# A change to a kernel

A Trainium2 kernel in raw Bass. Each change is traced through the code before it is run; then its result is given, and at the end why.

## The inputs

From the reference program:

~~~python
kernel_name = 'mk_gps_d1_gnn_r8_932bf4'
~~~

The reference program's inputs, by name, type and shape:

~~~text
x: float32 [6250, 256]
src: int32 [106250]
dst: int32 [106250]
edge_weight: float32 [106250]
L0_gnn_W1: float32 [256, 256]
L0_gnn_b1: float32 [256]
L0_gnn_W2: float32 [256, 256]
L0_gnn_b2: float32 [256]
L0_mix_Wqkv: float32 [256, 768]
L0_mix_Wout: float32 [256, 256]
L0_mix_gamma: float32 [256]
L0_ffn_Wr: float32 [256, 8]
L0_ffn_br: float32 [8]
L0_ffn_ln_g: float32 [8, 256]
L0_ffn_ln_b: float32 [8, 256]
L0_ffn_W1: float32 [8, 256, 1024]
L0_ffn_b1: float32 [8, 1024]
L0_ffn_W2: float32 [8, 1024, 256]
L0_ffn_b2: float32 [8, 256]
~~~

## The kernel

This version passes the check below. Parts that the changes do not touch are left out, as marked.

~~~python
import concourse.bass as bass
from concourse import mybir
from contextlib import ExitStack
F32 = mybir.dt.float32
F16 = mybir.dt.float16
I32 = mybir.dt.int32
U32 = mybir.dt.uint32
ALU = mybir.AluOpType
ACT = mybir.ActivationFunctionType
X = mybir.AxisListType.X
P = 128
N = 6250
D = 256
# ... lines 14 to 19 stand in the diff
PER_IT = 2 * HALF
# ... lines 21 to 31 stand in the diff
HC = H // P
CAP = NT * P + P
ROW = D + 4
NODE_CHAIN = 33
M_CHAIN = 2
SLOT_TILES = 2 * (-(-(2 * N // P + NEXP) // 2))
WSCALE = 64.0
def program(nc, x, src, dst, edge_weight, gnn_W1, gnn_b1, gnn_W2, gnn_b2, Wqkv, Wout, gamma,
            Wr, br, ln_g, ln_b, ffn_W1, ffn_b1, ffn_W2, ffn_b2, out):
    xn_table = nc.dram_tensor("xn_table", (N, D), F32, kind="Internal").ap()
    slots = nc.dram_tensor("slots", (NEXP * CAP + P, ROW), F32, kind="Internal").ap()
    with ExitStack() as ctx:
        base = ctx.enter_context(nc.sbuf_tensor("base", [P, NEXP], F32))
        pid = ctx.enter_context(nc.sbuf_tensor("pid", [P, 1], F32))
        ident = ctx.enter_context(nc.sbuf_tensor("ident", [P, P], F32))
        padrow = ctx.enter_context(nc.sbuf_tensor("padrow", [P, ROW], F32))
        banks = [ctx.enter_context(nc.psum_tensor(f"bank{i}", [P, 512], F32)) for i in range(8)]
        with ExitStack() as part:
            nodes_and_edges(nc, part, banks, base, pid, ident, padrow, xn_table, slots, x, src, dst, edge_weight,
                            gnn_W1, gnn_b1, gnn_W2, gnn_b2, Wqkv, Wout, gamma, Wr, br, out)
        with ExitStack() as part:
            experts(nc, part, banks, base, pid, ident, padrow, slots, ln_g, ln_b, ffn_W1, ffn_b1, ffn_W2, ffn_b2, out)
class Chain:
    def __init__(self, eng, sem, start=0):
        self.eng, self.sem, self.start, self.n = eng, sem, start, 0
    def did(self, ins):
        ins.then_inc(self.sem, 1)
        self.n += 1
    def __call__(self, ins):
        self.did(ins)
        self.eng.wait_ge(self.sem, self.start + self.n)
def nodes_and_edges(nc, part, banks, base, pid, ident, padrow, xn_table, slots, x, src, dst, edge_weight,
                    gnn_W1, gnn_b1, gnn_W2, gnn_b2, Wqkv, Wout, gamma, Wr, br, out):
    def sb(name, shape, dt=F32):
        return part.enter_context(nc.sbuf_tensor(name, shape, dt))
    def sem(name):
        return part.enter_context(nc.semaphore(name))
    acc_flat = sb("acc", [P, KC * ACCN])
    acc = acc_flat[:, :].rearrange("p (c n) -> p c n", c=KC)
    xall = acc_flat[:, 0:NT * D].rearrange("p (t d) -> p t d", d=D)
    st6 = sb("st6", [P, NT, 6])
    mean = sb("mean", [P, NT])
    rstd = sb("rstd", [P, NT])
    tmp49 = sb("tmp49", [P, NT])
# ... lines 76 to 79 left out
    kmax = sb("kmax", [P, KC])
    e_raw = sb("e_raw", [P, EB, P], I32)
    s_raw = sb("s_raw", [P, EB, P], I32)
    e_blk = sb("e_blk", [P, EB, P])
# ... lines 84 to 98 stand in the diff
    hot = [sb(f"hot{h}", [P, HALF, W]) for h in range(2)]
    gidx = sb("gidx", [P, 1], I32)
    gdw = sb("gdw", [P, 2])
    ghot = sb("ghot", [P, P])
    iota = sb("iota", [P, P])
# ... lines 104 to 158 left out
    slot = sb("slot", [P, 2], I32)
    tok = sb("tok", [P, 1])
    psE = [banks[0], banks[1]]
    psT = banks[2]
# ... lines 163 to 165 left out
    s_x = [sem(f"s_xload{g}") for g in range(7)]
    s_w = sem("s_w")
    s_e = sem("s_e")
    s_gp = sem("s_gp")
# ... lines 170 to 175 stand in the diff
    s_stored = sem("s_stored")
    s_xsTp = sem("s_xsTp")
    s_xsT = sem("s_xsT")
    s_kT = sem("s_kT")
    s_km = sem("s_km")
    s_wt = sem("s_wt")
    s_wtc = sem("s_wtc")
    s_nk = sem("s_nk")
# ... lines 184 to 189 stand in the diff
    s_table = sem("s_table")
    s_idx = sem("s_idx")
    s_got = [[sem(f"s_got{h}_{k}") for k in range(HALF)] for h in range(2)]
    s_mult = sem("s_mult")
    s_added = sem("s_added")
    s_ch = sem("s_ch")
# ... lines 196 to 237 left out
    NW = 14
    NCONST = 8
    def rows_of(t):
        return LAST if isinstance(t, int) and t == FULL else P
# ... lines 242 to 247 stand in the diff
        for g in range(6):
            sp.dma_start(xall[:, 8 * g:8 * g + 8, :],
                         x[8 * g * P:8 * (g + 1) * P, :].rearrange("(t p) d -> p t d", p=P)).then_inc(s_x[g], 16)
        sp.wait_ge(s_const, 3)
        sp.dma_start(xall[0:LAST, FULL, :], x[FULL * P:N, :]).then_inc(s_x[6], 16)
        with sp.Fori(0, 6) as g:
            for h in range(2):
                sp.wait_ge(s_xs, 2 * g + h + 1)
                sp.dma_start(xn_table[bass.ds((2 * g + h) * 4 * P, 4 * P), :].rearrange("(t p) d -> p t d", p=P),
# ... lines 257 to 260 left out
        sp.dma_start(xn_table[FULL * P:N, :], xs[0:LAST, 0, 0, :]).then_inc(s_tab[0], 16)
        sp.wait_ge(s_tab[0], 16 * 7)
        sp.dma_start(out[N:N + P, :], zeros[:, 0:D]).then_inc(s_out, 16)
        sp.sem_inc(s_table, 1)
        def context_load(t, c):
            rows = rows_of(t)
            sp.wait_ge(s_cT, t + 1)
            sp.dma_start(xin[0:rows, c % 2, :], xn_table[bass.ds(t * P, rows), :]).then_inc(s_cl[c % 2], 16)
        def node_load(t):
            rows = rows_of(t)
            sp.wait_ge(s_nT, t + 1)
            sp.dma_start(xn_in[0:rows, :], xn_table[bass.ds(t * P, rows), :]).then_inc(s_nl, 16)
            sp.wait_ge(s_x2free, t + 1)
            sp.dma_start(x_in[0:rows, :], x[bass.ds(t * P, rows), :]).then_inc(s_nlx, 16)
        def node_store(t):
            rows = rows_of(t)
            sp.wait_ge(s_x2, t + 1)
            sp.dma_start(out[bass.ds(t * P, rows), :], x2[0:rows, :]).then_inc(s_out, 16)
        with sp.Fori(0, CTX_IT) as i:
            for c in range(CTX):
                context_load(i * CTX + c, c)
        context_load(FULL, 0)
        with sp.Fori(0, FULL) as t:
            node_load(t)
            node_store(t)
        node_load(FULL)
        node_store(FULL)
        sp.wait_ge(s_out, 16 * NT + 16)
    @block.gpsimd
    def _(pool):
        def diagonal(buf, op, fill, pattern, mult, base_=0):
            return pool.affine_select(out=buf, in_=buf, compare_op=op, fill=fill, base=base_, pattern=pattern,
                                      channel_multiplier=mult)
        pool.memset(ident[:, :], 0.0).then_inc(s_gp, 1)
        pool.memset(tri[:, :], 1.0).then_inc(s_gp, 1)
        pool.iota(iota[:, :], pattern=[[1, P]], base=0, channel_multiplier=0,
                  allow_small_or_imprecise_dtypes=True).then_inc(s_gp, 1)
        pool.iota(pid[:, :], pattern=[[0, 1]], base=0, channel_multiplier=1,
                  allow_small_or_imprecise_dtypes=True).then_inc(s_gp, 1)
        pool.iota(iota8[:, :], pattern=[[1, NEXP]], base=0, channel_multiplier=0,
                  allow_small_or_imprecise_dtypes=True).then_inc(s_gp, 1)
        pool.iota(base[:, :], pattern=[[CAP, NEXP]], base=0, channel_multiplier=0,
                  allow_small_or_imprecise_dtypes=True).then_inc(s_gp, 1)
        pool.iota(floor_[:, :], pattern=[[P, EB]], base=0, channel_multiplier=1,
# ... lines 305 to 313 stand in the diff
            pool.dma_start(slots[NEXP * CAP + k * P // 2:NEXP * CAP + (k + 1) * P // 2, :], padrow[r, :]).then_inc(s_sc[k], 16)
        pool.wait_ge(s_flag, 1)
        pool.wait_ge(s_table, 1)
        bad = pool.value_load(flag[0:1, 0:1], min_val=0, max_val=1)
        with pool.If(bad):
            with pool.Fori(0, ET) as t:
                pool.wait_ge(s_gi, t + 1)
                pool.sem_inc(s_hold, 1)
                pool.indirect_dma_start(out=got[0][:, 0, :], out_offset=None, in_=xn_table[:, :],
                                        in_offset=bass.IndirectOffsetOnAxis(ap=gidx[:, 0:1], axis=0)).then_inc(s_gg, 16)
        def gathers(i, h):
            pool.wait_ge(s_idx, 2 * i + h + 1)
            pool.sem_inc(s_hold, 1)
            for k in range(HALF):
                pool.indirect_dma_start(out=got[h][:, k, :], out_offset=None, in_=xn_table[:, :],
                                        in_offset=bass.IndirectOffsetOnAxis(ap=idx[h][:, k:k + 1], axis=0)
                                        ).then_inc(s_got[h][k], 16)
        def scatters(t):
            rows = rows_of(t)
            pool.wait_ge(s_slot, t + 2)
            pool.sem_inc(s_hold, 1)
# ... lines 335 to 360 stand in the diff
        act.dma_start(wraw[:, 0, :, :], two(gnn_W1)).then_inc(s_w, 16)
        act.dma_start(wraw[:, 1, :, :], two(gnn_W2)).then_inc(s_w, 16)
        act.dma_start(wout[:, :, :], two(Wout)).then_inc(s_w, 16)
        act.dma_start(wr[:, :, :], two(Wr)).then_inc(s_w, 16)
# ... lines 365 to 370 left out
        def group_copy(g, h):
            act.wait_ge(s_xsTp, g + 3)
            act.wait_ge(s_kT, g + 1)
            for c in range(KC):
                last = act.activation(xsT[:, h, c, :], banks[c][:, :], ACT.Copy)
            last.then_inc(s_xsT, 1)
        with act.Fori(0, 6) as g:
# ... lines 378 to 381 left out
        for c in range(KC):
            last = act.activation(xsT[:, 0, c, 0:P], banks[c][:, 0:P], ACT.Copy)
        last.then_inc(s_xsT, 1)
        for m, wt in enumerate((w1T, w2T)):
            act.wait_ge(s_wt, m + 1)
            act.activation(wt[:, :, :].rearrange("p c n -> p (c n)"), banks[4 + m][:, :], ACT.Copy).then_inc(s_wtc, 1)
        def context(t, c):
# ... lines 389 to 392 left out
            act.activation(xT[:, h, :, 0:rows], psTc[h][:, 0:256].rearrange("p (c n) -> p c n", c=KC)[:, :, 0:rows],
                           ACT.Copy).then_inc(s_cx, 1)
        def context_exp(t, c):
# ... lines 396 to 400 left out
            act.activation(v[0:rows, h, :], psKV[h][0:rows, D:2 * D], ACT.Copy).then_inc(s_cek, 1)
# ... lines 402 to 408 left out
        context_exp(FULL, 0)
        def node(t):
            rows = rows_of(t)
            act.wait_ge(s_nT, t + 2)
            act.activation(nT[:, :, 0:rows], psT[:, 0:256].rearrange("p (c n) -> p c n", c=KC)[:, :, 0:rows],
                           ACT.Copy).then_inc(s_nTc, 1)
# ... lines 415 to 417 left out
            act.activation(gr[0:rows, :], banks[4][0:rows, 0:D], ACT.Copy).then_inc(s_gr, 1)
# ... lines 419 to 421 left out
            act.activation(qT[:, :, 0:rows], psT[:, 256:512].rearrange("p (c n) -> p c n", c=KC)[:, :, 0:rows],
                           ACT.Copy).then_inc(s_qTc, 1)
# ... lines 424 to 430 left out
            act.activation(x2T[:, :, 0:rows], banks[7][:, 0:256].rearrange("p (c n) -> p c n", c=KC)[:, :, 0:rows],
                           ACT.Copy).then_inc(s_x2Tc, 1)
            act.wait_ge(s_d, t + 1)
            act.activation(gt[0:rows, 1:2], gt[0:rows, 0:1], ACT.Exp).then_inc(s_ed, 1)
        with act.Fori(0, FULL) as t:
            node(t)
        node(FULL)
# ... lines 438 to 443 stand in the diff
        dve.memset(negk[:, :], 0.0).then_inc(s_const, 1)
        dve.memset(padrow[:, 0:D], 0.0).then_inc(s_const, 1)
        dve.memset(padrow[:, D + 1:ROW], 0.0).then_inc(s_const, 1)
# ... lines 447 to 460 stand in the diff
        one(dve.tensor_tensor(tmp49[:, :], tmp49[:, :], tmp49[:, :], ALU.mult))
        one(dve.tensor_scalar(tmp49[:, :], tmp49[:, :], 0.25, 1e-5, op0=ALU.mult, op1=ALU.add))
        one(dve.tensor_tensor(rstd[:, :], st6[:, :, 2], st6[:, :, 5], ALU.add))
        dve.scalar_tensor_tensor(out=tmp49[:, :], in0=rstd[:, :], scalar=1.0 / D, in1=tmp49[:, :],
                                 op0=ALU.mult, op1=ALU.add).then_inc(s_var, 1)
        dve.wait_ge(s_std, 1)
        one(dve.reciprocal(rstd[:, :], rstd[:, :]))
        def normalise(t, h, k):
            return dve.tensor_scalar(xs[:, h, k, :], xall[:, bass.ds(t, 1), :].rearrange("p a d -> p (a d)"),
                                     mean[:, bass.ds(t, 1)], rstd[:, bass.ds(t, 1)], op0=ALU.subtract, op1=ALU.mult)
        def key_max(g, cols):
            dve.wait_ge(s_kT, g + 3)
            for c in range(KC):
                last = dve.reduce_max(kmaxg[:, c, bass.ds(g, 1)], banks[2 + c][:, 0:cols], axis=X)
# ... lines 475 to 482 left out
        with dve.Fori(0, 5) as g:
# ... lines 484 to 491 left out
        normalise(FULL, 0, 0).then_inc(s_xs, 1)
# ... lines 493 to 495 left out
        dve.memset(acc_flat[:, :], 0.0).then_inc(s_dve, 1)
        one.n += 1
        one(dve.reduce_max(kmax[:, :], kmaxg[:, :, :], axis=X))
        dve.tensor_scalar(kmax[:, :], kmax[:, :], -1.0, None, op0=ALU.mult).then_inc(s_nk, 1)
        dve.wait_ge(s_nkc, 1)
# ... lines 501 to 537 stand in the diff
            with dve.Fori(0, ET) as t:
                dve.tensor_scalar(gidx[:, :], srcT[:, bass.ds(t, 1)], 0.0, None, op0=ALU.add).then_inc(s_gi, 1)
                dve.tensor_scalar(gdw[:, 0:1], dabT[:, bass.ds(t, 1)], 0.0, None, op0=ALU.add)
                dve.tensor_scalar(gdw[:, 1:2], wallT[:, bass.ds(t, 1)], 0.0, None, op0=ALU.add)
                dve.memset(node0[:, :], 0.0).then_inc(s_gc, 1)
                dve.wait_ge(s_gc, t * (3 * NT + 1) + 1)
                dve.sem_inc(s_holdv, 1)
                with dve.Fori(0, NT) as n:
                    done = t * (3 * NT + 1) + 1 + n * 3
                    dve.tensor_scalar(ghot[:, :], iota[:, :], node0[:, 0:1], gdw[:, 0:1], op0=ALU.add, op1=ALU.is_equal).then_inc(s_gc, 1)
                    dve.wait_ge(s_gc, done + 1)
                    dve.tensor_scalar(ghot[:, :], ghot[:, :], gdw[:, 1:2], None, op0=ALU.mult).then_inc(s_gc, 1)
                    dve.wait_ge(s_gc, done + 2)
                    dve.sem_inc(s_gd, 1)
                    dve.tensor_scalar(node0[:, :], node0[:, :], float(P), None, op0=ALU.add)
                    dve.wait_ge(s_gm, t * NT + n + 1)
# ... lines 554 to 593 stand in the diff
            rows = rows_of(t)
            r = slice(0, rows)
            ch = Chain(dve, s_dve, CH0 + M_CHAIN + t * NODE_STEPS)
            dve.wait_ge(s_nTc, t + 1)
            dve.scalar_tensor_tensor(out=sT[:, :, 0:rows], in0=nT[:, :, 0:rows], scalar=1.0,
                                     in1=acc[:, :, bass.ds(t * P, rows)], op0=ALU.add, op1=ALU.mult).then_inc(s_sT, 1)
# ... lines 600 to 602 left out
            ch(dve.reduce_max(hd[r, 0, :], q8, axis=X))
            dve.tensor_tensor(qs8, q8, hd[r, 0, :].unsqueeze(2).to_broadcast([rows, HEADS, DH]), ALU.subtract).then_inc(s_qs, 1)
            dve.wait_ge(s_eq, t + 1)
            ch(dve.reduce_sum(hd[r, 1, :], eq8, axis=X))
            ch(dve.reciprocal(hd[r, 2, :], hd[r, 1, :]))
            dve.tensor_tensor(qn8, eq8, hd[r, 2, :].unsqueeze(2).to_broadcast([rows, HEADS, DH]), ALU.mult).then_inc(s_qn, 1)
            dve.wait_ge(s_gr, t + 1)
            dve.scalar_tensor_tensor(out=gl[r, :], in0=gr[r, :], scalar=0.2, in1=gr[r, :], op0=ALU.mult, op1=ALU.max).then_inc(s_lk, 1)
# ... lines 611 to 613 left out
            ch(dve.bn_stats(bn[r, 0, :], banks[6][r, 0:D]))
            dve.sem_inc(s_holdv, 1)
            ch(dve.bn_aggr(mv[r, 0, :], bn[r, 0, :]))
            dve.tensor_scalar(ss[r, 1:2], mv[r, 0, 1:2], 1e-5, None, op0=ALU.add).then_inc(s_v, 1)
# ... lines 618 to 620 left out
            ch.did(dve.tensor_scalar(t2[r, :], banks[6][r, 0:D], mv[r, 0, 0:1], rs[r, 1:2], op0=ALU.subtract, op1=ALU.mult))
            dve.wait_ge(s_nlx, 16 * t + 16)
            dve.scalar_tensor_tensor(out=t1[r, :], in0=gl[r, :], scalar=rs[r, 0:1], in1=x_in[r, :],
                                     op0=ALU.mult, op1=ALU.add).then_inc(s_x2free, 1)
# ... lines 625 to 628 left out
            dve.tensor_tensor(x2[r, :], t1[r, :], t3[r, :], ALU.add).then_inc(s_x2, 1)
            dve.wait_ge(s_x2, t + 1)
            for k, (a, b) in ((1, (x2, x2n)), (2, (x2n, row))):
# ... lines 632 to 634 left out
                dve.tensor_scalar(ss[r, k + 1:k + 2], mv[r, k, 1:2], 1e-5, None, op0=ALU.add).then_inc(s_v, 1)
# ... lines 636 to 650 left out
            dve.tensor_tensor(gt[r, 0:1], top[r, 1:2], top[r, 0:1], ALU.subtract).then_inc(s_d, 1)
# ... lines 652 to 655 left out
            dve.tensor_tensor(oh[r, 2, :], oh[r, 0, :], oh[r, 1, :], ALU.add).then_inc(s_both, 1)
# ... lines 657 to 674 left out
        dve.wait_ge(s_cc, NT + 2)
        one(dve.reciprocal(ksum[:, :], psC[:, D:D + KC]))
        one(dve.tensor_scalar(ksum[:, :], ksum[:, :], float(DH) ** -0.5, None, op0=ALU.mult))
        for c in range(KC):
            for b in range(P // DH):
                b_ = slice(b * DH, (b + 1) * DH)
# ... lines 681 to 683 left out
        for c in range(KC):
            last = dve.tensor_scalar(M[:, c, :], banks[6][:, c * D:(c + 1) * D], ksum[:, c:c + 1], None, op0=ALU.mult)
        last.then_inc(s_M, 1)
        assert M_CHAIN == one.start + one.n - CH0, one.n - CH0
        with dve.Fori(CTX_IT + 1, EIT) as i:
            edges(i, 0)
            node(i - (CTX_IT + 1), lambda: edges(i, 1))
        with dve.Fori(EIT - CTX_IT - 1, FULL) as t:
            node(t)
        node(FULL)
    @block.tensor
    def _(pe):
        def mm(o, lhsT, rhs, start, stop, **kw):
            return pe.matmul(o, lhsT, rhs, start=start, stop=stop, **kw)
        pe.sem_inc(s_kT, 2)
        pe.sem_inc(s_cT, 2)
        pe.sem_inc(s_ckv, 2)
        pe.sem_inc(s_cc, 2)
        pe.sem_inc(s_nT, 1)
        pe.sem_inc(s_stored, 2)
# ... lines 704 to 711 stand in the diff
                for o in range(KC):
                    last = pe.transpose(banks[4 + m][:, c * D + o * P:c * D + (o + 1) * P], wraw[:, m, o, c * P:(c + 1) * P], ident[:, :])
            last.then_inc(s_wt, 1)
        def group(g, h, tiles):
            pe.wait_ge(s_xs, g + 1)
            pe.wait_ge(s_xsT, g + 2)
            for c in range(KC):
                for k in range(tiles):
                    last = pe.transpose(banks[c][:, k * P:(k + 1) * P], xs[:, h, k, c * P:(c + 1) * P], ident[:, :])
# ... lines 721 to 723 left out
            for o in range(KC):
                for c in range(KC):
                    last = mm(banks[2 + o][:, 0:tiles * P], wqkv[:, c, D + o * P:D + (o + 1) * P],
# ... lines 727 to 730 left out
        with pe.Fori(0, 6) as g:
            for h in range(2):
                group(2 * g + h, h, 4)
        group(12, 0, 1)
        pe.wait_ge(s_nk, 1)
# ... lines 736 to 754 stand in the diff
            with pe.Fori(0, ET) as t:
                pe.wait_ge(s_gg, 16 * t + 16)
                pe.sem_inc(s_holdp, 1)
                with pe.Fori(0, NT) as n:
                    pe.wait_ge(s_gd, t * NT + n + 1)
                    for c in range(KC):
                        last = mm(banks[7][:, c * P:(c + 1) * P], got[0][:, 0, c * P:(c + 1) * P], ghot[:, :], True, True)
                    last.then_inc(s_gm, 1)
        pe.sem_inc(s_added, 2)
        pe.sem_inc(s_cx, 2)
        pe.sem_inc(s_cek, 2)
# ... lines 766 to 776 stand in the diff
            pe.wait_ge(s_cl[h], load_count(t, c))
            pe.wait_ge(s_cx, t + 1)
            for k in range(KC):
                last = pe.transpose(psTc[h][:, k * P:k * P + rows], xin[0:rows, h, k * P:(k + 1) * P], ident[0:rows, 0:rows])
            last.then_inc(s_cT, 1)
        def ctx_kv(t, c):
# ... lines 783 to 785 left out
            for k in range(KC):
                mm(psKV[h][0:rows, :], xT[:, h, k, 0:rows], wqkv[:, k, D:3 * D], k == 0, False)
            mm(psKV[h][0:rows, :], ones[0:1, 0:rows], negk[0:1, :], False, True).then_inc(s_ckv, 1)
        def ctx_sum(t, c):
            h, rows = c % 2, rows_of(t)
            last_tile = isinstance(t, int) and t == FULL
            pe.wait_ge(s_cek, t + 3)
            for k in range(KC):
                mm(psC[:, k * P:(k + 1) * P], v[0:rows, h, k * P:(k + 1) * P], ek[0:rows, h, k * P:(k + 1) * P], False, False, skip_group_check=True)
                last = mm(psC[:, D + k:D + k + 1], ek[0:rows, h, k * P:(k + 1) * P], ones[0:rows, 0:1], False, last_tile, skip_group_check=True)
            last.then_inc(s_cc, 1)
# ... lines 797 to 803 stand in the diff
            edges(i, 0)
            for c in range(CTX):
                t = i * CTX + c
                ctx_T(t, c)
                if c:
                    ctx_kv(t - 1, c - 1)
                if c == CTX // 2:
# ... lines 811 to 813 left out
            t = i * CTX + CTX
            ctx_kv(t - 1, CTX - 1)
            ctx_sum(t - 2, CTX - 2)
            ctx_sum(t - 1, CTX - 1)
        it[0] = CTX_IT
        edges(CTX_IT, 0)
        ctx_T(FULL, 0)
        ctx_kv(FULL, 0)
        ctx_sum(FULL, 0)
        edges(CTX_IT, 1)
        pe.wait_ge(s_bd, 1)
        for c in range(KC):
            last = mm(banks[6][:, c * D:(c + 1) * D], bd[:, c, :], wout[:, c, :], True, True)
        last.then_inc(s_mp, 1)
        pe.wait_ge(s_M, 1)
        def node_in(t):
# ... lines 830 to 844 left out
            mm(banks[4][0:rows, 0:D], sT[:, 1, 0:rows], w2T[:, 1, :], False, True).then_inc(s_g, 1)
# ... lines 846 to 849 left out
        def node_out(t):
# ... lines 851 to 863 left out
            mm(lo, ones[0:1, 0:rows], br_row[0:1, :], False, True).then_inc(s_lg, 1)
            pe.wait_ge(s_both, t + 1)
            mm(banks[7][0:rows, 264:264 + NEXP], tri[0:rows, 0:rows], oh[0:rows, 2, :], True, True)
            mm(banks[7][:, 272:272 + NEXP], ones[0:rows, :], oh[0:rows, 2, :], True, True).then_inc(s_rank, 1)
# ... lines 868 to 877 left out
def experts(nc, part, banks, base, pid, ident, padrow, slots, ln_g, ln_b, ffn_W1, ffn_b1, ffn_W2, ffn_b2, out):
    def sb(name, shape, dt=F32):
        return part.enter_context(nc.sbuf_tensor(name, shape, dt))
    def sem(name):
        return part.enter_context(nc.semaphore(name))
# ... lines 883 to 895 left out
    ends = sb("ends", [P, NEXP])
# ... lines 897 to 908 left out
    xh, xl = (sb(n, [P, 2, KC, P], F16) for n in ("xh", "xl"))
# ... lines 910 to 916 left out
    psT = [banks[0], banks[7]]
# ... lines 918 to 920 left out
    s_ch = sem("f_ch")
# ... lines 922 to 936 left out
    s_T = sem("f_T")
    s_xh = sem("f_xh")
    s_xl = sem("f_xl")
    s_H = sem("f_H")
# ... lines 941 to 949 left out
    JT = SLOT_TILES // 2
    block = part.enter_context(nc.Block())
    @block.sync
    def _(sp):
# ... lines 954 to 966 left out
        with sp.Fori(0, JT) as i:
            for h in range(2):
# ... lines 969 to 971 left out
                sp.dma_start(xe[:, h, :], slots[bass.ds(r, P), :]).then_inc(s_xe[h], 16)
    @block.gpsimd
    def _(pool):
        pool.iota(ks[:, :], pattern=[[P, NT]], base=0, channel_multiplier=0,
                  allow_small_or_imprecise_dtypes=True).then_inc(s_c, 1)
        pool.iota(js[:, :], pattern=[[1, SLOT_TILES]], base=0, channel_multiplier=0,
                  allow_small_or_imprecise_dtypes=True).then_inc(s_c, 1)
        pool.iota(reg0[:, :], pattern=[[CAP, NEXP]], base=0, channel_multiplier=0,
                  allow_small_or_imprecise_dtypes=True).then_inc(s_c, 1)
        pool.wait_ge(s_pad, 1)
        for e in range(NEXP):
            pool.indirect_dma_start(out=slots[:, :], out_offset=bass.IndirectOffsetOnAxis(ap=padi[:, e:e + 1], axis=0),
                                    in_=padrow[:, :], in_offset=None).then_inc(s_padded, 16)
        with pool.Fori(0, JT) as i:
            for h in range(2):
# ... lines 987 to 994 left out
                pool.indirect_dma_start(out=out[:, :], out_offset=bass.IndirectOffsetOnAxis(ap=toki[h][:, 0:1], axis=0),
                                        in_=yg[:, h, :], in_offset=None, compute_op=ALU.add).then_inc(s_add, 16)
            pool.wait_ge(s_add, 32 * i + 32)
            pool.sem_inc(s_g, 1)
    @block.scalar
    def _(act):
        for e in range(NEXP):
            act.wait_ge(s_w1s, e + 1)
# ... lines 1003 to 1012 stand in the diff
            for c in range(4):
# ... lines 1014 to 1034 stand in the diff
        dve.wait_ge(s_c, 3)
        ch(dve.tensor_tensor(cnt[:, :], base[:, :], reg0[:, :], ALU.subtract))
        ch(dve.tensor_scalar(padf[:, :], base[:, :], pid[:, 0:1], None, op0=ALU.add))
        dve.tensor_copy(padi[:, :], padf[:, :]).then_inc(s_pad, 1)
        ch(dve.tensor_tensor(big[:, :, 0:NT], cnt[:, :].unsqueeze(2).to_broadcast([P, NEXP, NT]),
                             ks[:, :].unsqueeze(1).to_broadcast([P, NEXP, NT]), ALU.is_gt))
        ch(dve.reduce_sum(tiles[:, :], big[:, :, 0:NT], axis=X))
        ch(dve.tensor_copy(ends[:, 0:1], tiles[:, 0:1]))
        for e in range(1, NEXP):
            ch(dve.tensor_tensor(ends[:, e:e + 1], ends[:, e - 1:e], tiles[:, e:e + 1], ALU.add))
        ch(dve.tensor_tensor(big[:, :, :], js[:, :].unsqueeze(1).to_broadcast([P, NEXP, SLOT_TILES]),
                             ends[:, :].unsqueeze(2).to_broadcast([P, NEXP, SLOT_TILES]), ALU.is_ge))
        ch(dve.reduce_sum(ej[:, :], big[:, :, :].rearrange("p e j -> p j e"), axis=X))
        ch(dve.tensor_tensor(big[:, :, :], big[:, :, :], tiles[:, :].unsqueeze(2).to_broadcast([P, NEXP, SLOT_TILES]), ALU.mult))
        ch(dve.reduce_sum(sj[:, :], big[:, :, :].rearrange("p e j -> p j e"), axis=X))
        ch(dve.tensor_tensor(sj[:, :], js[:, :], sj[:, :], ALU.subtract))
        ch(dve.tensor_scalar(sj[:, :], sj[:, :], float(P), None, op0=ALU.mult))
        ch(dve.scalar_tensor_tensor(out=ro[:, :], in0=ej[:, :], scalar=float(CAP), in1=sj[:, :], op0=ALU.mult, op1=ALU.add))
        ch(dve.tensor_scalar(ro[:, :], ro[:, :], float(NEXP * CAP), None, op0=ALU.min))
        ch(dve.tensor_copy(roff[:, :], ro[:, :]))
        ch(dve.tensor_scalar(sj[:, :], ej[:, :], float(NEXP - 1), None, op0=ALU.min))
# ... lines 1056 to 1062 left out
        for e in range(NEXP):
            dve.wait_ge(s_pb, e + 1)
            ch(dve.tensor_tensor(b1[:, e * HC:(e + 1) * HC], b1[:, e * HC:(e + 1) * HC], banks[1][:, (e % 2) * HC:(e % 2) * HC + HC], ALU.add))
            for c in range(KC):
                last = dve.tensor_scalar(w1s[:, c * H:(c + 1) * H], w1s[:, c * H:(c + 1) * H], gT[:, c, e:e + 1], WSCALE,
                                         op0=ALU.mult, op1=ALU.mult)
            last.then_inc(s_w1s, 1)
            dve.wait_ge(s_hi, e + 1)
            dve.tensor_tensor(w1l[:, e * W1N:(e + 1) * W1N], w1s[:, :], w1h[:, e * W1N:(e + 1) * W1N], ALU.subtract)
            dve.wait_ge(s_hi2, e + 1)
            dve.scalar_tensor_tensor(out=w2l[:, e * W2N:(e + 1) * W2N], in0=w2s[:, :], scalar=WSCALE,
                                     in1=w2h[:, e * W2N:(e + 1) * W2N], op0=ALU.mult, op1=ALU.subtract).then_inc(s_lo, 1)
# ... lines 1075 to 1078 left out
        dve.sem_inc(s_H, 4)
        dve.sem_inc(s_hh, 2)
        def split_x(j, h):
            dve.wait_ge(s_xe[h], 16 * (j // 2 if isinstance(j, int) else pair(j, h)) + 16)
            dve.tensor_scalar(gates[:, bass.ds(j, 1)], xe[:, h, D + 1:D + 2], ej[:, bass.ds(j, 1)], None, op0=ALU.is_equal).then_inc(s_gt, 1)
            dve.tensor_scalar(tokf[:, bass.ds(j, 1)], xe[:, h, D:D + 1], 0.0, None, op0=ALU.add)
# ... lines 1085 to 1090 stand in the diff
        at = [None, None]
        def pair(j, h):
            return at[h]
        def split_h(j, h):
            dve.wait_ge(s_Y, j + 1)
            for m in range(2):
# ... lines 1097 to 1099 left out
                last = dve.tensor_tensor(hl[:, h, 4 * m:4 * m + 4, :], h32[:, h, 4 * m:4 * m + 4, :], hh[:, h, 4 * m:4 * m + 4, :], ALU.subtract)
            last.then_inc(s_hl, 1)
        def gated(j, h, i):
            e = dve.value_load(eidx[0:1, bass.ds(j, 1)], min_val=0, max_val=NEXP - 1)
            dve.wait_ge(s_Y, j + 3)
            dve.scalar_tensor_tensor(out=y[:, h, :], in0=psY[h][:, 0:D], scalar=1.0 / WSCALE,
                                     in1=b2[:, bass.ds(e * D, D)], op0=ALU.mult, op1=ALU.add).then_inc(s_y1, 1)
            dve.wait_ge(s_y1, j + 1)
            dve.wait_ge(s_g, i + 1)
            dve.tensor_scalar(toki[h][:, :], tokf[:, bass.ds(j, 1)], 0.0, None, op0=ALU.add)
            dve.tensor_scalar(yg[:, h, :], y[:, h, :], gates[:, bass.ds(j, 1)], None, op0=ALU.mult).then_inc(s_y, 1)
        split_x(0, 0)
        split_x(1, 1)
        split_h(0, 0)
        with dve.Fori(0, JT - 1) as i:
            at[0] = i + 1
            split_x(2 * i + 2, 0)
# ... lines 1117 to 1126 left out
    def _(pe):
        pe.sem_inc(s_T, 2)
# ... lines 1129 to 1146 left out
        def transposes(j, h, i):
# ... lines 1148 to 1151 left out
            last.then_inc(s_T, 1)
        def up(j, h, between=None):
# ... lines 1154 to 1156 left out
            for m in range(2):
                for c in range(4):
                    first = True
                    for k in range(KC):
                        at = bass.ds(e + (k * H + (4 * m + c) * P), P)
                        for w, xp in ((w1h, xh), (w1h, xl), (w1l, xh)):
                            last = pe.matmul(psH[h][m][:, c * P:(c + 1) * P], w[:, at], xp[:, h, k, :], start=first,
                                             stop=k == KC - 1 and w is w1l)
                            first = False
                last.then_inc(s_H, 1)
# ... lines 1167 to 1211 left out
~~~

## The check

Each version is built for the chip and then run in the instruction-level simulator with its race detector on. The run must end, and the outputs must be finite and agree with the reference within bounds. A version can fail by a data race, a semaphore race, a deadlock, NaN or inf, wrong values, a read of memory that it has not written, or a refusal by the build. The simulator fills memory that was never written with NaN and refuses most reads of bytes that still belong to an earlier tile. The race detector takes semaphore waits and drains, with what follows from them, as order. Queue order serves between TensorE's matmuls and transposes, except in the row-tile case below; on another engine it does not order a compute instruction's write after an earlier compute instruction's read, whatever the distance. It also counts as data races, when nothing orders them, two engines on one PSUM bank and 32-partition quadrant, reads included; two matmuls from different row tiles of one tiling mode into one bank and quadrant; and two Pool instructions in which different Q7 cores both read or both write the same 16 partitions, the cores being counted from each operand's start partition. A wait on an engine's compute instruction covers its earlier compute instructions. Most reads of SBUF or PSUM bytes last written under another tensor's name are refused, padding included.

## Change 1, to the kernel above

~~~diff
--- before.py
+++ after.py
@@ -14,6 +14,7 @@
 KC = D // P
 NT = -(-N // P)
 FULL = N // P
+LAG = 8
 LAST = N - FULL * P
 E = 106250
 HALF = 8
@@ -21,11 +22,12 @@
 EIT = -(-E // (P * PER_IT))
 ET = EIT * PER_IT
 EB = -(-ET // P)
-W = 32
+GROUP = 4
+W = 64
 ACCN = NT * P + W
 HEADS = 8
 DH = D // HEADS
-CTX = 6
+CTX = 4
 CTX_IT = FULL // CTX
 NEXP = 8
 H = 1024
@@ -84,15 +86,19 @@
     s_blk = sb("s_blk", [P, EB, P])
     w_blk = sb("w_blk", [P, EB, P])
     floor_ = sb("floor_", [P, EB])
-    bad3 = sb("bad3", [P, 3, EB * P])
+    dabs = sb("dabs", [P, EB, P])
+    gbase = sb("gbase", [P, EB])
+    ends = sb("edge_ends", [P, 3, EB])
     badc = sb("badc", [P, 1])
     good = sb("good", [P, 1])
     flag = sb("flag", [P, 1], I32)
-    dst0 = sb("dst0", [1, EB * P], I32)
-    dstT = sb("dstT", [P, ET + PER_IT])
+    dst0 = sb("dst0", [1, ET // GROUP], I32)
+    dwT = sb("dwT", [P, 2, ET + PER_IT])
+    dstT, wT = dwT[:, 0, :], dwT[:, 1, :]
+    dw = [sb(f"dw{h}", [P, 2, HALF]) for h in range(2)]
+    first4 = sb("first4", [P, P])
     dabT = sb("dabT", [P, ET + PER_IT])
     srcT = sb("srcT", [P, ET + PER_IT])
-    wT = sb("wT", [P, ET + PER_IT])
     wallT = sb("wallT", [P, ET + PER_IT])
     idx = [sb(f"idx{h}", [P, HALF], I32) for h in range(2)]
     got = [sb(f"got{h}", [P, HALF, D]) for h in range(2)]
@@ -170,6 +176,7 @@
     s_const = sem("s_const")
     s_dve = sem("s_dve")
     s_var = sem("s_var")
+    s_st = sem("s_st")
     s_std = sem("s_std")
     s_xs = sem("s_xs")
     s_tab = [sem(f"s_tab{h}") for h in range(2)]
@@ -184,6 +191,9 @@
     s_nkc = sem("s_nkc")
     s_blkT = sem("s_blkT")
     s_blkc = sem("s_blkc")
+    s_raw0 = sem("s_raw0")
+    s_dabs = sem("s_dabs")
+    s_gb = sem("s_gb")
     s_bad = sem("s_bad")
     s_badb = sem("s_badb")
     s_flag = sem("s_flag")
@@ -242,6 +252,7 @@
     block = part.enter_context(nc.Block())
     @block.sync
     def _(sp):
+        sp.wait_ge(s_raw0, 1)
         sp.dma_start(e_raw[:, 0:EB - 1, :], dst[0:(EB - 1) * P * P].rearrange("(b p e) -> p b e", p=P, e=P)).then_inc(s_e, 16)
         LB = ET - (EB - 1) * P
         sp.dma_start(e_raw[0:LB, EB - 1, :], dst[(EB - 1) * P * P:ET * P].rearrange("(p e) -> p e", e=P)).then_inc(s_e, 16)
@@ -305,9 +316,12 @@
                   allow_small_or_imprecise_dtypes=True).then_inc(s_gp, 1)
         pool.iota(padrow[:, D:D + 1], pattern=[[0, 1]], base=N, channel_multiplier=1,
                   allow_small_or_imprecise_dtypes=True).then_inc(s_gp, 1)
-        pool.wait_ge(s_gp, 8)
+        pool.memset(first4[:, :], 1.0).then_inc(s_gp, 1)
+        pool.wait_ge(s_gp, 9)
         diagonal(ident[:, :], ALU.not_equal, 1.0, [[-1, P]], 1).then_inc(s_gp, 1)
         diagonal(tri[:, :], ALU.is_gt, 0.0, [[1, P]], -1).then_inc(s_gp, 1)
+        view = first4[:, :].rearrange("p (g r) -> p g r", r=GROUP)
+        diagonal(view, ALU.is_equal, 0.0, [[-GROUP, P // GROUP], [0, GROUP]], 1).then_inc(s_gp, 1)
         pool.wait_ge(s_const, 10)
         for k in range(2):
             r = slice(k * P // 2, (k + 1) * P // 2)
@@ -335,26 +349,28 @@
             for k in range(2):
                 pool.indirect_dma_start(out=slots[:, :], out_offset=bass.IndirectOffsetOnAxis(ap=slot[0:rows, k:k + 1], axis=0),
                                         in_=row[0:rows, :], in_offset=None).then_inc(s_sc[k], 16)
-        with pool.Fori(0, CTX_IT + 1) as i:
+        with pool.Fori(0, CTX_IT + 2) as i:
             gathers(i, 0)
             gathers(i, 1)
-        with pool.Fori(CTX_IT + 1, EIT) as i:
+        with pool.Fori(CTX_IT + 2, EIT) as i:
             gathers(i, 0)
+            scatters(i - (CTX_IT + 2))
             gathers(i, 1)
-            scatters(i - (CTX_IT + 1))
-        with pool.Fori(EIT - CTX_IT - 1, FULL) as t:
+        with pool.Fori(EIT - CTX_IT - 2, FULL) as t:
             scatters(t)
         scatters(FULL)
         for k in range(2):
             pool.wait_ge(s_sc[k], 16 * NT + 16)
     @block.scalar
     def _(act):
+        act.wait_ge(s_raw0, 2)
         act.dma_start(s_raw[:, 0:EB - 1, :], src[0:(EB - 1) * P * P].rearrange("(b p e) -> p b e", p=P, e=P)).then_inc(s_e, 16)
         LB = ET - (EB - 1) * P
         act.dma_start(s_raw[0:LB, EB - 1, :], src[(EB - 1) * P * P:ET * P].rearrange("(p e) -> p e", e=P)).then_inc(s_e, 16)
         act.dma_start(w_blk[:, 0:EB - 1, :], edge_weight[0:(EB - 1) * P * P].rearrange("(b p e) -> p b e", p=P, e=P)).then_inc(s_e, 16)
         act.dma_start(w_blk[0:LB, EB - 1, :], edge_weight[(EB - 1) * P * P:ET * P].rearrange("(p e) -> p e", e=P)).then_inc(s_e, 16)
-        act.dma_start(dst0[0:1, 0:ET], dst[0:ET * P].rearrange("(t e) -> e t", e=P)[0:1, :], allow_slow_non_contiguous=True).then_inc(s_e, 16)
+        act.dma_start(dst0[0:1, :], dst[0:ET * P].rearrange("(t e) -> e t", e=GROUP * P)[0:1, :],
+                      allow_slow_non_contiguous=True).then_inc(s_e, 16)
         def two(ap):
             return ap.rearrange("(c p) n -> p c n", p=P)
         act.dma_start(wqkv[:, :, :], two(Wqkv)).then_inc(s_w, 16)
@@ -438,6 +454,8 @@
     @block.vector
     def _(dve):
         one = Chain(dve, s_dve)
+        dve.memset(e_raw[:, EB - 1, :], 0).then_inc(s_raw0, 1)
+        dve.memset(s_raw[:, EB - 1, :], 0).then_inc(s_raw0, 1)
         dve.memset(xall[:, FULL, :], 0.0).then_inc(s_const, 1)
         dve.memset(ones[:, :], 1.0).then_inc(s_const, 1)
         dve.memset(zeros[:, :], 0.0).then_inc(s_const, 1)
@@ -447,14 +465,43 @@
         dve.memset(bd[:, :, :], 0.0).then_inc(s_const, 1)
         for buf in (srcT, dstT, wT):
             dve.memset(buf[:, ET:ET + PER_IT], 0.0).then_inc(s_const, 1)
+        LB = ET - (EB - 1) * P
+        dve.wait_ge(s_e, 16 * 7)
+        dve.wait_ge(s_gp, 12)
+        dve.tensor_copy(dabs[:, :, :], e_raw[:, :, :]).then_inc(s_dabs, 1)
+        one.did(dve.tensor_copy(s_blk[:, :, :], s_raw[:, :, :]))
+        one.did(dve.tensor_scalar(floor_[:, :], floor_[:, :], float(P // PER_IT), -float(P * LAG), op0=ALU.mult, op1=ALU.add))
+        dve.wait_ge(s_gb, 1)
+        one(dve.tensor_copy(gbase[:, :], banks[6][:, 0:EB]))
+        one(dve.tensor_tensor(e_blk[:, :, :], dabs[:, :, :], gbase[:, :].unsqueeze(2).to_broadcast([P, EB, P]), ALU.subtract))
+        one.did(dve.reduce_max(ends[:, 0, :], e_blk[:, :, :], axis=X))
+        one(dve.tensor_reduce(ends[:, 1, :], e_blk[:, :, :], axis=X, op=ALU.min))
+        one.did(dve.tensor_tensor(ends[:, 2, :], ends[:, 1, :], gbase[:, :], ALU.add))
+        one.did(dve.tensor_scalar(ends[:, 0, :], ends[:, 0, :], float(W), None, op0=ALU.is_ge))
+        one(dve.tensor_scalar(ends[:, 1, :], ends[:, 1, :], 0.0, None, op0=ALU.is_lt))
+        one(dve.tensor_tensor(ends[:, 2, :], ends[:, 2, :], floor_[:, :], ALU.is_lt))
+        one(dve.memset(ends[LB:P, :, EB - 1:EB], 0.0))
+        dve.reduce_max(badc[:, :], ends[:, :, :].rearrange("p k b -> p (k b)"), axis=X).then_inc(s_bad, 1)
+        for b in range(EB):
+            n = P if b < EB - 1 else LB
+            dve.wait_ge(s_blkT, b + 1)
+            dve.tensor_copy(srcT[:, b * P:b * P + n], banks[4][:, 0:n])
+            dve.tensor_copy(dstT[:, b * P:b * P + n], banks[5][:, 0:n])
+            dve.tensor_copy(dabT[:, b * P:b * P + n], banks[6][:, 0:n])
+            dve.tensor_copy(wallT[:, b * P:b * P + n], banks[7][:, 0:n]).then_inc(s_blkc, 1)
+        dve.wait_ge(s_badb, 1)
+        one(dve.reduce_max(good[:, :], banks[6][:, 0:P], axis=X))
+        one(dve.tensor_copy(flag[:, :], good[:, :]))
+        one(dve.tensor_scalar(good[:, :], good[:, :], -1.0, 1.0, op0=ALU.mult, op1=ALU.add))
+        one(dve.tensor_scalar(wT[:, 0:ET], wallT[:, 0:ET], good[:, 0:1], None, op0=ALU.mult))
+        one(dve.tensor_copy(tok[:, :], pid[:, :]))
         for g in range(6):
             dve.wait_ge(s_x[g], 16)
             with dve.Fori(8 * g, 8 * g + 8) as t:
-                dve.bn_stats(st6[:, bass.ds(t, 1), :], xall[:, bass.ds(t, 1), :]).then_inc(s_dve, 1)
+                dve.bn_stats(st6[:, bass.ds(t, 1), :], xall[:, bass.ds(t, 1), :]).then_inc(s_st, 1)
         dve.wait_ge(s_x[6], 16)
-        dve.bn_stats(st6[:, FULL, :], xall[:, FULL, :]).then_inc(s_dve, 1)
-        one.n = NT
-        dve.wait_ge(s_dve, NT)
+        dve.bn_stats(st6[:, FULL, :], xall[:, FULL, :]).then_inc(s_st, 1)
+        dve.wait_ge(s_st, NT)
         one(dve.tensor_tensor(mean[:, :], st6[:, :, 1], st6[:, :, 4], ALU.add))
         one(dve.tensor_scalar(mean[:, :], mean[:, :], 0.5, None, op0=ALU.mult))
         one(dve.tensor_tensor(tmp49[:, :], st6[:, :, 1], st6[:, :, 4], ALU.subtract))
@@ -501,37 +548,6 @@
         dve.tensor_copy(negk[0:1, 0:D], banks[6][0:1, 0:D]).then_inc(s_nkc, 1)
         dve.wait_ge(s_w, 16 * 9)
         dve.tensor_tensor(bsum[0:1, :], brow[0:1, 0, :], brow[0:1, 1, :], ALU.add).then_inc(s_wtc, 1)
-        dve.wait_ge(s_e, 16 * 7)
-        dve.wait_ge(s_gp, 10)
-        LB = ET - (EB - 1) * P
-        pieces = [(b, P if b < EB - 1 else LB) for b in range(EB)]
-        for b, n in pieces:
-            dve.tensor_copy(s_blk[0:n, b, :], s_raw[0:n, b, :])
-            one(dve.tensor_copy(e_blk[0:n, b, :], e_raw[0:n, b, :]))
-        one(dve.tensor_scalar(floor_[:, :], floor_[:, :], float(P // PER_IT), -float(P * CTX_IT), op0=ALU.mult, op1=ALU.add))
-        one(dve.memset(bad3[:, :, :], 0.0))
-        for b, n in pieces:
-            cols = slice(b * P, (b + 1) * P)
-            one(dve.tensor_scalar(bad3[0:n, 0, cols], e_blk[0:n, b, :], floor_[0:n, b:b + 1], None, op0=ALU.is_lt))
-            one(dve.tensor_copy(bad3[0:n, 1, cols], e_blk[0:n, b, :]))
-            one(dve.tensor_scalar(e_blk[0:n, b, :], e_blk[0:n, b, :], bad3[0:n, 1, b * P:b * P + 1], None, op0=ALU.subtract))
-            one(dve.tensor_scalar(bad3[0:n, 2, cols], e_blk[0:n, b, :], 0.0, None, op0=ALU.is_lt))
-            one(dve.tensor_tensor(bad3[0:n, 0, cols], bad3[0:n, 0, cols], bad3[0:n, 2, cols], ALU.max))
-            one(dve.tensor_scalar(bad3[0:n, 2, cols], e_blk[0:n, b, :], float(W), None, op0=ALU.is_ge))
-            one(dve.tensor_tensor(bad3[0:n, 0, cols], bad3[0:n, 0, cols], bad3[0:n, 2, cols], ALU.max))
-        dve.reduce_max(badc[:, :], bad3[:, 0, :], axis=X).then_inc(s_bad, 1)
-        for b, n in pieces:
-            dve.wait_ge(s_blkT, b + 1)
-            dve.tensor_copy(srcT[:, b * P:b * P + n], banks[4][:, 0:n])
-            dve.tensor_copy(dstT[:, b * P:b * P + n], banks[5][:, 0:n])
-            dve.tensor_copy(dabT[:, b * P:b * P + n], banks[6][:, 0:n])
-            dve.tensor_copy(wallT[:, b * P:b * P + n], banks[7][:, 0:n]).then_inc(s_blkc, 1)
-        dve.wait_ge(s_badb, 1)
-        one(dve.reduce_max(good[:, :], banks[6][:, 0:P], axis=X))
-        one(dve.tensor_copy(flag[:, :], good[:, :]))
-        one(dve.tensor_scalar(good[:, :], good[:, :], -1.0, 1.0, op0=ALU.mult, op1=ALU.add))
-        one(dve.tensor_scalar(wT[:, 0:ET], wallT[:, 0:ET], good[:, 0:1], None, op0=ALU.mult))
-        one(dve.tensor_copy(tok[:, :], pid[:, :]))
         dve.sem_inc(s_flag, 1)
         bad = dve.value_load(flag[0:1, 0:1], min_val=0, max_val=1)
         with dve.If(bad):
@@ -554,40 +570,35 @@
                     dve.tensor_tensor(acc[:, :, bass.ds(n * P, P)], acc[:, :, bass.ds(n * P, P)],
                                       banks[7][:, 0:256].rearrange("p (c n) -> p c n", c=KC), ALU.add).then_inc(s_gc, 1)
                     dve.wait_ge(s_gc, done + 3)
-        STEPS = 2 + HALF
-        def adds(i, h):
+        STEPS = 1 + HALF // GROUP
+        d0 = [dve.alloc_register(f"first_dst{g}") for g in range(PER_IT // GROUP)]
+        def stage(t, h, before):
+            dve.tensor_scalar(idx[h][:, :], srcT[:, bass.ds(t, HALF)], 0.0, None, op0=ALU.add)
+            dve.tensor_scalar(dw[h][:, :, :], dwT[:, :, bass.ds(t, HALF)], 0.0, None, op0=ALU.add).then_inc(s_ch, 1)
+            dve.wait_ge(s_ch, before + 1)
+            for k in range(HALF):
+                last = dve.tensor_scalar(hot[h][:, k, :], iota[:, 0:W], dw[h][:, 0, k:k + 1], dw[h][:, 1, k:k + 1],
+                                         op0=ALU.is_equal, op1=ALU.mult)
+            last.then_inc(s_idx, 1)
+        def adds(i, h, before):
+            if h == 0:
+                dve.load(d0, dst0[0:1, bass.ds(i * (PER_IT // GROUP), PER_IT // GROUP)])
             dve.wait_ge(s_mult, 2 * i + h + 1)
-            t0 = i * PER_IT + h * HALF
-            before = 4 + (2 * i + h) * STEPS
-            for k in range(HALF):
-                d0 = dve.value_load(dst0[0:1, bass.ds(t0 + k, 1)], min_val=0, max_val=N - 1)
-                if k:
-                    dve.wait_ge(s_ch, before + k)
-                view = acc[:, :, bass.ds(d0, W)]
-                dve.tensor_tensor(view, view, psE[h][:, k * 64:k * 64 + 64].rearrange("p (c w) -> p c w", c=KC),
+            for g in range(HALF // GROUP):
+                if g:
+                    dve.wait_ge(s_ch, before + g)
+                first = dve.snap(d0[h * (HALF // GROUP) + g], min_val=0, max_val=N - 1)
+                view = acc[:, :, bass.ds(first, W)]
+                dve.tensor_tensor(view, view, psE[h][:, g * KC * W:(g + 1) * KC * W].rearrange("p (c w) -> p c w", c=KC),
                                   ALU.add).then_inc(s_ch, 1)
-            dve.wait_ge(s_ch, before + HALF)
+            dve.wait_ge(s_ch, before + HALF // GROUP)
             dve.sem_inc(s_added, 1)
-        def stage_next(i, h):
-            t = (i + 1) * PER_IT + h * HALF
-            before = 4 + (2 * i + h) * STEPS + HALF
-            dve.tensor_scalar(idx[h][:, :], srcT[:, bass.ds(t, HALF)], 0.0, None, op0=ALU.add).then_inc(s_ch, 1)
-            dve.tensor_tensor(hot[h][:, :, :], iota[:, 0:W].unsqueeze(1).to_broadcast([P, HALF, W]),
-                              dstT[:, bass.ds(t, HALF)].unsqueeze(2).to_broadcast([P, HALF, W]), ALU.is_equal).then_inc(s_ch, 1)
-            dve.wait_ge(s_ch, before + 2)
-            dve.tensor_tensor(hot[h][:, :, :], hot[h][:, :, :],
-                              wT[:, bass.ds(t, HALF)].unsqueeze(2).to_broadcast([P, HALF, W]), ALU.mult).then_inc(s_idx, 1)
         def edges(i, h):
-            adds(i, h)
-            stage_next(i, h)
+            before = 2 + (2 * i + h) * STEPS
+            adds(i, h, before)
+            stage((i + 1) * PER_IT + h * HALF, h, before + HALF // GROUP)
         for h in range(2):
-            t = h * HALF
-            dve.tensor_copy(idx[h][:, :], srcT[:, t:t + HALF]).then_inc(s_ch, 1)
-            dve.tensor_tensor(hot[h][:, :, :], iota[:, 0:W].unsqueeze(1).to_broadcast([P, HALF, W]),
-                              dstT[:, t:t + HALF].unsqueeze(2).to_broadcast([P, HALF, W]), ALU.is_equal).then_inc(s_ch, 1)
-            dve.wait_ge(s_ch, 2 * h + 2)
-            dve.tensor_tensor(hot[h][:, :, :], hot[h][:, :, :],
-                              wT[:, t:t + HALF].unsqueeze(2).to_broadcast([P, HALF, W]), ALU.mult).then_inc(s_idx, 1)
+            stage(h * HALF, h, h)
         NODE_STEPS = NODE_CHAIN
         CH0 = one.start + one.n
         def node(t, between=None):
@@ -704,8 +715,21 @@
         pe.sem_inc(s_xsTp, 2)
         pe.sem_inc(s_x2free, 1)
         pe.sem_inc(s_slot, 1)
-        pe.wait_ge(s_gp, 10)
+        pe.wait_ge(s_gp, 12)
         pe.wait_ge(s_const, 10)
+        pe.wait_ge(s_dabs, 1)
+        mm(banks[6][:, 0:EB], first4[:, :], dabs[:, :, 0], True, True).then_inc(s_gb, 1)
+        pe.wait_ge(s_bad, 1)
+        LB = ET - (EB - 1) * P
+        for b in range(EB):
+            n = P if b < EB - 1 else LB
+            if b:
+                pe.wait_ge(s_blkc, b)
+            for bank, a in ((4, s_blk[0:n, b, :]), (5, e_blk[0:n, b, :]), (6, dabs[0:n, b, :]), (7, w_blk[0:n, b, :])):
+                last = pe.transpose(banks[bank][:, 0:n], a, ident[0:n, 0:n])
+            last.then_inc(s_blkT, 1)
+        pe.wait_ge(s_blkc, EB)
+        mm(banks[6][:, 0:P], badc[:, 0:1].to_broadcast([P, P]), ident[:, :], True, True).then_inc(s_badb, 1)
         pe.wait_ge(s_w, 16 * 9)
         for m in range(2):
             for c in range(KC):
@@ -736,19 +760,6 @@
         for c in range(KC):
             last = mm(banks[6][0:1, c * P:(c + 1) * P], kmax[:, c:c + 1], ident[:, :], True, True)
         last.then_inc(s_nkc, 1)
-        pe.wait_ge(s_nkc, 2)
-        pe.wait_ge(s_wtc, 3)
-        pe.wait_ge(s_bad, 1)
-        LB = ET - (EB - 1) * P
-        for b in range(EB):
-            n = P if b < EB - 1 else LB
-            if b:
-                pe.wait_ge(s_blkc, b)
-            for bank, a in ((4, s_blk[0:n, b, :]), (5, e_blk[0:n, b, :]), (6, bad3[0:n, 1, b * P:(b + 1) * P]), (7, w_blk[0:n, b, :])):
-                last = pe.transpose(banks[bank][:, 0:n], a, ident[0:n, 0:n])
-            last.then_inc(s_blkT, 1)
-        pe.wait_ge(s_blkc, EB)
-        mm(banks[6][:, 0:P], badc[:, 0:1].to_broadcast([P, P]), ident[:, :], True, True).then_inc(s_badb, 1)
         pe.wait_ge(s_flag, 1)
         bad = pe.value_load(flag[0:1, 0:1], min_val=0, max_val=1)
         with pe.If(bad):
@@ -766,11 +777,13 @@
         def edges(i, h):
             pe.wait_ge(s_added, 2 * i + h + 1)
             pe.wait_ge(s_idx, 2 * i + h + 1)
-            for k in range(HALF):
-                pe.wait_ge(s_got[h][k], 16 * i + 16)
-                for c in range(KC):
-                    last = mm(psE[h][:, k * 64 + c * W:k * 64 + (c + 1) * W], got[h][:, k, c * P:(c + 1) * P],
-                              hot[h][:, k, :], True, True)
+            for g in range(HALF // GROUP):
+                for k in range(g * GROUP, (g + 1) * GROUP):
+                    pe.wait_ge(s_got[h][k], 16 * i + 16)
+                    for c in range(KC):
+                        last = mm(psE[h][:, (g * KC + c) * W:(g * KC + c + 1) * W], got[h][:, k, c * P:(c + 1) * P],
+                                  hot[h][:, k, :], g == 0 and k == 0 and c == 0, k == HALF - 1 and c == KC - 1,
+                                  skip_group_check=True)
             last.then_inc(s_mult, 1)
         def ctx_T(t, c):
             h, rows = c % 2, rows_of(t)
@@ -797,7 +810,7 @@
         it = [None]
         def load_count(t, c):
             return 16 * (CTX // 2) * it[0] + 16 * (c // 2) + 16
-        pe.wait_ge(s_blkc, EB)
+        pe.wait_ge(s_wtc, 3)
         mm(psC[:, 0:D + KC], zeros[:, 0:P], zeros[:, 0:D + KC], True, False, skip_group_check=True)
         with pe.Fori(0, CTX_IT) as i:
             it[0] = i
@@ -1003,10 +1016,6 @@
             act.activation(w1h[:, e * W1N:(e + 1) * W1N], w1s[:, :], ACT.Copy).then_inc(s_hi, 1)
             act.wait_ge(s_l[1], 16 * e + 16)
             act.activation(w2h[:, e * W2N:(e + 1) * W2N], w2s[:, :], ACT.Copy, scale=WSCALE).then_inc(s_hi2, 1)
-        def split_x(j, h):
-            act.wait_ge(s_T, j + 3)
-            act.wait_ge(s_H, 2 * j + 2)
-            act.activation(xh[:, h, :, :].rearrange("p c n -> p (c n)"), psT[h][:, 0:256], ACT.Copy).then_inc(s_xh, 1)
         def gelu(j, h, m, e8):
             act.wait_ge(s_H, 2 * j + 5 + m)
             act.sem_inc(s_hold, 1)
@@ -1014,21 +1023,16 @@
                 last = act.activation(h32[:, h, 4 * m + c, :], psH[h][m][:, c * P:(c + 1) * P], ACT.Gelu,
                                       bias=b1[:, bass.ds(e8 + (4 * m + c), 1)], scale=1.0 / WSCALE)
             last.then_inc(s_gelu, 1)
-        def tile(j, h, more=True):
+        def tile(j, h):
             act.wait_ge(s_hl, j + 1)
             act.sem_inc(s_hold, 1)
             e8 = act.value_load(eidx[0:1, bass.ds(j, 1)], min_val=0, max_val=NEXP - 1) * HC
             gelu(j, h, 0, e8)
-            if more:
-                split_x(j + 1, 1 - h)
             gelu(j, h, 1, e8)
         act.wait_ge(s_tab, 1)
-        split_x(0, 0)
-        with act.Fori(0, JT - 1) as i:
+        with act.Fori(0, JT) as i:
             tile(2 * i, 0)
             tile(2 * i + 1, 1)
-        tile(SLOT_TILES - 2, 0)
-        tile(SLOT_TILES - 1, 1, more=False)
     @block.vector
     def _(dve):
         ch = Chain(dve, s_ch)
@@ -1085,6 +1089,9 @@
             dve.wait_ge(s_gt, j + 1)
             dve.scalar_tensor_tensor(out=gates[:, bass.ds(j, 1)], in0=gates[:, bass.ds(j, 1)], scalar=xe[:, h, D + 3:D + 4],
                                      in1=xe[:, h, D + 2:D + 3], op0=ALU.mult, op1=ALU.add)
+            dve.wait_ge(s_T, j + 3)
+            dve.wait_ge(s_H, 2 * j + 2)
+            dve.tensor_copy(xh[:, h, :, :].rearrange("p c n -> p (c n)"), psT[h][:, 0:256]).then_inc(s_xh, 1)
             dve.wait_ge(s_xh, j + 1)
             dve.tensor_tensor(xl[:, h, :, :].rearrange("p c n -> p (c n)"), psT[h][:, 0:256],
                               xh[:, h, :, :].rearrange("p c n -> p (c n)"), ALU.subtract).then_inc(s_xl, 1)
~~~

### Trace

1. The diff, in order.
   - Constants: LAG=8, GROUP=4, W 32→64, CTX 6→4.
   - Buffers: `bad3` goes. `dabs`, `gbase`, `ends`, `dwT`, `dw`, `first4` come. `dst0` holds 208 entries.
   - Semaphores: s_st, s_raw0, s_dabs, s_gb.
   - SP and ACT loads wait on s_raw0.
   - Pool: `first4` memset and mask, s_gp up to 12, scatters one iteration later and between the two gathers.
   - DVE: the edge check moves to the front and is rewritten, bn_stats counts on s_st, `stage` and `adds` are regrouped.
   - PE: gbase matmul into bank 6, transposes moved forward, grouped edge matmuls, psC waits on s_wtc.
   - Experts: the xh copy moves from ACT to DVE.

2. Sizes. N=6250 gives NT=49, FULL=48. HALF=8 gives PER_IT=16, EIT=52, ET=832, EB=7, LB=64. ACCN=49*128+64=6336. `dst0` has 832/4=208 entries and the strided source has 106496/512=208. CTX_IT=12, and 12*4=48 covers FULL.

3. Do the loads meet the memsets? DVE zeroes `e_raw[:, EB - 1, :]` and then `s_raw[:, EB - 1, :]`, each with s_raw0 +1. SP waits for 1, ACT for 2. Both increments come from one engine in its order, so each wait covers its own memset. Rows 64..127 of block 6 are thus zeros before `dabs` and `s_blk` are copied in full. `w_blk` is still transposed only over 0:n.

4. Is s_gp 12 reachable? Eight earlier increments, `first4` makes nine, and three masks make twelve. s_const: seven memsets plus three for srcT, dstT, wT make ten. Both counts agree with the waits.

5. What does `first4` hold? The mask keeps 1 where q-4g=0, so column 4g+r has its one at row 4g. The matmul with `dabs[:, :, 0]` puts into gbase[p,b] the first destination of p's group of four tiles. It writes bank 6 columns 0..6. DVE reads them after `dve.wait_ge(s_gb, 1)`. PE waits s_dabs first, so the chain also orders DVE's later reads of `dabs`. Sound.

6. The DVE chain, with `one.n` from 0. `did` only increments; only the call form waits, and it waits after its instruction.
   - n=1 s_blk and n=2 floor_ are `did`; n=3 gbase waits 3; n=4 e_blk waits 4.
   - n=5 `one.did(dve.reduce_max(ends[:, 0, :]...` ; n=6 the min into `ends[:, 1, :]` waits 6. Both reductions are finished here.
   - n=7 `one.did(dve.tensor_tensor(ends[:, 2, :], ends[:, 1, :], gbase[:, :], ALU.add))` reads row 1, no wait.
   - n=8 `one.did(dve.tensor_scalar(ends[:, 0, :], ...` no wait.
   - n=9 `one(dve.tensor_scalar(ends[:, 1, :], ends[:, 1, :], 0.0, None, op0=ALU.is_lt))` writes row 1; the wait for 9 comes after it issues.

7. Is n=9's write of row 1 ordered after n=7's read of it? The last wait before n=9 is s_dve>=6, which n=7 comes after. No other wait, drain or sem handshake stands between 7 and 9. The check states that on an engine other than TensorE queue order does not order a write after an earlier read, whatever the distance. The Trainium skill's page on VectorE describes the pipeline drain as a start-to-start gap and not a data-visibility fence, so it supplies no closing order under the check. The accessed bytes are the same: [128 partitions, 7 floats] of `edge_ends` row 1. This is an unordered read-write pair, met on every run, since the code lies on no branch.

8. The rest of the chain: n=10 `ends[:, 2, :]` in place follows the wait for 9; n=11 memsets partitions 64..127 of column 6 and waits; `badc` follows. No second pair there.

9. Edge window. Floor is 8*tile-1024; the largest tile touching node block t is below 16(t+9), iteration at most t+8, and node t runs in DVE iteration t+13. The bound is conservative. Sorted averages of about 17 edges per node advance about 30 nodes per group, below W=64, and the flag covers the rest.

10. Edge matmuls. psE[h] uses 2*2*64=256 columns. One start, at g=0,k=0,c=0, clears the bits of the whole bank; later first touches overwrite and the other tiles of a group add, as the Trainium skill's PSUM page describes. DVE adds group g from columns g*128..g*128+127, matching. Closed.

11. Step counts. The two first stages use before 0 and 1, leaving s_ch=2. STEPS=3: trip i=0,h=0 waits 3, 4, then stage waits 5; h=1 starts at 5; the last trip, i=51,h=1, starts at 2+103*3=311. `dw[h]` is rewritten only after s_mult, which follows s_idx of the previous `hot`. Ordered.

12. Pool order. Gathers run 0..13 alone; then scatters(i-14) sits between gathers(i,0) and gathers(i,1). Node i-14 belongs to DVE iteration i-1, while gathers(i,0) need stage i-1. No cycle shows: 38 scatters in the loop, then 38..47, then 48. The lines inside `node` that wait on s_sc are left out.

13. bn_stats: 48+1=49=NT on s_st. The later `one` waits no longer share counts with it. psC start waits s_wtc 3, which all three increments make; DVE's bsum follows the bank 6 copies.

14. Experts. DVE now waits s_T j+3 and s_H 2j+2 before writing xh, the same waits ACT had, and then s_xh before xl reads. ACT loses its copies and its loop covers JT pairs in full. The PE lines that consume these are partly left out; no fault shows in print.

15. Weighing. Counts, shapes and masks hold. The one fault found is step 7: the in-place comparison on `ends[:, 1, :]` is not held behind the add that reads that row. It is certain on every schedule and comes early in the run, before any node work. Values would probably be right, so the failure expected is the detector's report of a data race.

Verdict before the run: it fails with a data race (chance of passing: 6 in 100).

### Result

The version passed the check.

## Why change 1 passed

A near version failed with a data race:

~~~text
PsumBankConflict: PSUM bank conflict (core 0): PE WRITE(bank5) and the earlier Activation READ(bank5) both use PSUM bank 5, partitions 0-31, and nothing orders them: the earlier instruction is Activation instruction #43 and engine PE is only synchronized with Activation instructions through #41.
Prior Instruction I-455 : ACT Activation wait:S[s_wt]>=2 out=[dt.float32@w2T_set:[[512, 128], [1, 512]]] in=[dt.float32@bank5_set:[[512, 128], [1, 512]], 0, 1, 0] func=ActivationFunctionType.Copy  update:S[s_wtc]++1
[cut]
~~~

From that version to this one:

~~~diff
--- before.py
+++ after.py
@@ -811,5 +811,5 @@
         def load_count(t, c):
             return 16 * (CTX // 2) * it[0] + 16 * (c // 2) + 16
-        pe.wait_ge(s_blkc, EB)
+        pe.wait_ge(s_wtc, 3)
         mm(psC[:, 0:D + KC], zeros[:, 0:P], zeros[:, 0:D + KC], True, False, skip_group_check=True)
         with pe.Fori(0, CTX_IT) as i:
~~~

The riskiest place is the hand-over of bank 5. ACT copies `w1T` and `w2T` out of `banks[4 + m]` and increments `s_wtc` each time; DVE's `bsum` add gives the third increment. The change deletes PE's `pe.wait_ge(s_wtc, 3)` ahead of the edge transposes and moves that block in front of the weight transposes. `s_blkc` therefore reaches `EB` = 7 before `w2T` is copied, and waiting on it no longer implies that ACT is done.

The near version still had `pe.wait_ge(s_blkc, EB)` before the `psC` matmul. Its message names `I-455`, the `w2T` copy (Activation #43), against a PE write of bank 5, with PE synchronised only through #41. The PE instruction is not named; the zero matmul into `psC` is likely, since it directly follows the one line that differs. With `pe.wait_ge(s_wtc, 3)` there, no later PE write can overtake either copy.

The deciding rule, two engines on one bank and quadrant needing order, is in the check and the message. The Trainium skill's PSUM page agrees, counting reads. In the passing kernel before the change, the deleted wait, together with the old place of the block, gave this protection.

The trace in hindsight. Step 7 went wrong as a forecast. It took `one(dve.tensor_scalar(ends[:, 1, :], ends[:, 1, :], 0.0, None, op0=ALU.is_lt))` after the add reading the same row as a certain report. The absence of a printed wait between chain counts 7 and 9 is correctly counted, and the check's wording about a write after a read supports the suspicion. The passing version contains that pair and the run reported nothing. No message says why, so the detector's reason is not established, and the pass settles nothing about the chip. "Certain on every schedule" was too strong.

Step 13 reached the real place but closed it in half a line: "psC start waits s_wtc 3, which all three increments make". It did not ask which ACT reads that wait protects. The removed `pe.wait_ge(s_wtc, 3)` and ACT's reads of `banks[4 + m]` showed it. The recounted chain, `STEPS` and scatter numbers hold.

To carry over. When a PE block and its waits move earlier, list the PSUM readers each deleted wait covered, and check that a wait on those readers stands before the next PE write to their banks.
